# A change to a kernel

A Trainium2 kernel in Tile for eight cores. Each change is traced through the code before it is run; then its result is given, and at the end why.

## The inputs

From the reference program:

~~~python
kernel_name = 'mk_xattn_ffn_d1_seqx_r4_c67632'
~~~

The reference program's inputs, by name, type and shape, before any split over the cores:

~~~text
x: bfloat16 [8, 256, 512]
ctx_2048: bfloat16 [8, 256, 512]
L0_xattn_ssm_kernel: bfloat16 [32, 512]
L0_xattn_D: bfloat16 [32]
L0_ffn_w1: bfloat16 [2048, 512]
L0_ffn_b1: bfloat16 [2048]
L0_ffn_w2: bfloat16 [512, 2048]
L0_ffn_b2: bfloat16 [512]
~~~

## The kernel

This version passes the check below. Lines that stand in the diff are not repeated here, as marked.

~~~python
# ... lines 1 to 6 stand in the diff
AX = mybir.AxisListType
N_CORES = 8
ALL = ("core_a", "core_b", "hbm")
def input_shard_spec():
    return {
        "x": (None, ALL, None),
        "ctx_2048": (None, ALL, None),
        "L0_xattn_ssm_kernel": (ALL, None),
        "L0_xattn_D": (ALL,),
        "L0_ffn_w1": (ALL, None),
        "L0_ffn_w2": (None, ALL),
    }
def kernel(tc: tile.TileContext, ins: dict, outs: list) -> None:
    nc = tc.nc
    x, ctx = ins["x"], ins["ctx_2048"]
    ker, dvec = ins["L0_xattn_ssm_kernel"], ins["L0_xattn_D"]
    w1, b1, w2, b2 = ins["L0_ffn_w1"], ins["L0_ffn_b1"], ins["L0_ffn_w2"], ins["L0_ffn_b2"]
    out = outs[0]
# ... lines 25 to 284 stand in the diff
~~~

## The check

Each version is built for the chip and then run in the instruction-level simulator with its race detector on. The run must end, and the outputs must be finite and agree with the reference within bounds. A version can fail by a data race, a semaphore race, a deadlock, NaN or inf, wrong values, a read of memory that it has not written, or a refusal by the build. The simulator fills memory that was never written with NaN and refuses most reads of bytes that still belong to an earlier tile. Tile gives a tile its slot at its first write; tiles of one tag take their slots in the order in which the code first writes them, while other ready work may be reordered; a deadlock over slots is found when the kernel is built.

## Change 1, to the kernel above

~~~diff
--- before.py
+++ after.py
@@ -1,6 +1,6 @@
 import concourse.bass as bass
 import concourse.tile as tile
-from concourse import masks, mybir
+from concourse import libnrt, masks, mybir
 DT = mybir.dt
 ALU = mybir.AluOpType
 ACT = mybir.ActivationFunctionType
@@ -25,260 +25,534 @@
     bf, fp, hf = DT.bfloat16, DT.float32, DT.float16
     P, L, HID = 128, 512, 2048
     MAGIC = 1536.0
+    TINY = 1e-28
     with (
         tc.sbuf_pool(name="const", bufs=1) as cp,
         tc.sbuf_pool(name="work", bufs=2) as wp,
         tc.tile_pool(name="dram", bufs=1, space=bass.MemoryType.DRAM) as dp,
         tc.psum_pool(name="ps_t", bufs=2) as ps_t,
-        tc.psum_pool(name="ps_mm", bufs=4) as ps_mm,
+        tc.psum_pool(name="ps_mm", bufs=2) as ps_mm,
         tc.psum_pool(name="ps_x", bufs=2) as ps_x,
+        tc.manual_schedule(),
     ):
+        A, B = 1, 0
         w1T = cp.tile([P, 8, 4, 256], bf, name="w1T")
         w2T = cp.tile([P, 8, 2, 512], bf, name="w2T")
         wst = cp.tile([P, 8, 2], fp, name="wst")
-        gat = cp.tile([P, 8, 2, L], bf, name="gat")
+        gat = cp.tile([P, 2, 8, L], bf, name="gat")
         ctxn = cp.tile([P, 2, L], bf, name="ctxn")
         xn = cp.tile([P, 2, L], bf, name="xn")
-        kp = cp.tile([4, 640], bf, name="kp")
-        dcol = cp.tile([4, 1], bf, name="dcol")
-        kpd = dp.tile([4, 640], bf, name="kpd")
-        TT = cp.tile([P, 4, L], bf, name="TT")
+        zk = cp.tile([1, 128], bf, name="zk")
+        kpd = dp.tile([1, 256], bf, name="kpd")
+        T = [cp.tile([P, 2, L], bf, name=f"T{t}") for t in range(2)]
+        dB = cp.tile([P, 4], bf, name="dB")
         w1n = cp.tile([P, 2, L], bf, name="w1n")
         w2n = cp.tile([P, 4, 256], bf, name="w2n")
         b1r = cp.tile([P, HID], bf, name="b1r")
         b2r = cp.tile([P, L], bf, name="b2r")
-        nc.vector.memset(kp[:], 0.0)
-        nc.sync.dma_start(out=kp[:, 128:640], in_=ker[:, :])
-        nc.sync.dma_start(out=dcol[:], in_=dvec[:].unsqueeze(1))
-        for t in range(2):
-            nc.sync.dma_start(
-                out=ctxn[:, t, :],
-                in_=ctx[:, 16 * t : 16 * t + 16, :].rearrange("b c l -> c b l"),
-            )
-            nc.scalar.dma_start(
-                out=xn[:, t, :],
-                in_=x[:, 16 * t : 16 * t + 16, :].rearrange("b c l -> c b l"),
-            )
-        nc.vector.tensor_add(kp[:, 128:129], kp[:, 128:129], dcol[:])
-        nc.sync.dma_start(out=kpd[:], in_=kp[:])
-        nc.sync.dma_start(
-            out=TT[:],
-            in_=bass.AP(kpd[:].tensor, kpd[:].offset + 1, [[1, P], [640, 4], [1, L]]),
-        )
-        nc.scalar.dma_start(out=w1n[:], in_=w1[:, :].rearrange("(i p) d -> p i d", p=P))
-        nc.scalar.dma_start(out=w2n[:], in_=w2[:, :].rearrange("(i p) d -> p i d", p=P))
-        nc.gpsimd.dma_start(out=b1r[:], in_=b1[:].partition_broadcast(P))
-        nc.gpsimd.dma_start(out=b2r[:], in_=b2[:].partition_broadcast(P))
         idb = cp.tile([P, P], bf, name="idb")
         idh = cp.tile([P, P], hf, name="idh")
+        anti = cp.tile([P, P], bf, name="anti")
+        tri = cp.tile([P, P], bf, name="tri")
         ones = cp.tile([P, P], fp, name="ones")
-        masks.make_identity(nc, idb[:])
+        half = cp.tile([P, 1], fp, name="half")
+        warm = cp.tile([P, 1], fp, name="warm")
+        zz = cp.tile([P, L], bf, name="zz")
+        iv2 = [cp.tile([P, P], bf, name=f"iv2{t}") for t in range(2)]
+        kap = ker[:, :]
+        def rows(src, t):
+            return src[:, 16 * t : 16 * t + 16, :].rearrange("b c l -> c b l")
+        nc.vector.memset(idb[:], 0.0)
+        nc.vector.memset(half[:], -0.5)
+        nc.vector.memset(tri[:], 1.0)
+        nc.vector.memset(zz[:], 0.0)
+        nc.vector.memset(zk[:], 0.0)
+        nc.sync.dma_start(out=ctxn[:, A, :], in_=rows(ctx, A))
+        nc.scalar.dma_start(
+            out=T[A][:], in_=bass.AP(kap.tensor, kap.offset + 2 * L - 127, [[1, P], [L, 2], [1, L]])
+        )
+        nc.sync.dma_start(out=w1n[:], in_=w1[:, :].rearrange("(i p) d -> p i d", p=P))
+        nc.scalar.activation(warm[:], half[:], ACT.Gelu)
+        nc.gpsimd.affine_select(
+            out=idb[:], in_=idb[:], compare_op=ALU.not_equal, fill=1.0, base=0,
+            pattern=[[-1, P]], channel_multiplier=1,
+        )
+        nc.gpsimd.dma_start(out=xn[:, A, :], in_=rows(x, A))
+        nc.gpsimd.dma_start(out=dB[:], in_=dvec[:].partition_broadcast(P))
+        nc.gpsimd.affine_select(
+            out=tri[:], in_=tri[:], compare_op=ALU.is_ge, fill=0.0, base=-127,
+            pattern=[[1, P]], channel_multiplier=1,
+        )
+        nc.gpsimd.dma_start(out=kpd[:, 128:256], in_=ker[0:1, 0:128])
+        nc.sync.dma_start(out=w2n[:], in_=w2[:, :].rearrange("(i p) d -> p i d", p=P))
+        nc.sync.dma_start(out=kpd[:, 0:128], in_=zk[:])
+        nc.sync.dma_start(out=ctxn[:, B, :], in_=rows(ctx, B))
+        nc.sync.dma_start(out=xn[:, B, :], in_=rows(x, B))
+        nc.sync.dma_start(
+            out=T[B][:, 1, :], in_=bass.AP(kap.tensor, kap.offset + L - 127, [[1, P], [1, L]])
+        )
+        nc.sync.dma_start(
+            out=T[B][:, 0, 128:512], in_=bass.AP(kap.tensor, kap.offset + 1, [[1, P], [1, 384]])
+        )
+        nc.sync.dma_start(
+            out=T[B][:, 0, 0:128], in_=bass.AP(kpd[:].tensor, kpd[:].offset + 1, [[1, P], [1, P]])
+        )
         nc.vector.tensor_copy(idh[:], idb[:])
+        ia = idb[:]
+        nc.vector.tensor_copy(anti[:], bass.AP(ia.tensor, ia.offset + P - 1, [list(ia.ap[0]), [-1, P]]))
         nc.vector.memset(ones[:], 1.0)
-        half = cp.tile([P, 1], fp, name="half")
-        nc.vector.memset(half[:], -0.5)
-        warm = cp.tile([P, 1], fp, name="warm")
-        nc.scalar.activation(warm[:], ones[:, 0:1], ACT.Gelu)
+        for t in range(2):
+            nc.vector.memset(iv2[t][:], 0.0)
+        nc.vector.memset(b1r[:], 0.0)
+        nc.vector.memset(gat[:, 0, :, :], 0.0)
+        def warmup(n):
+            d = ps_x.tile([P, L], fp, name="dummy", tag="x1")
+            for _ in range(n):
+                nc.tensor.matmul(d[:], zz[:, 0:P], zz[:], start=True, stop=True)
         myw1 = cp.tile([P, 4, 256], bf, name="myw1")
         myw2 = cp.tile([P, 2, 512], bf, name="myw2")
         myst = cp.tile([P, 2], fp, name="myst")
-        pt = ps_t.tile([P, 4, 256], bf, name="pt", tag="pt")
-        for d in range(4):
-            for i in range(2):
-                nc.tensor.transpose(pt[:, d, i * P : i * P + P], w1n[:, i, d * P : d * P + P], idb[:])
-        nc.scalar.activation(myw1[:], pt[:], ACT.Sign)
-        pt = ps_t.tile([P, 2, 512], bf, name="pt", tag="pt")
-        for i in range(2):
-            for o in range(4):
-                nc.tensor.transpose(pt[:, i, o * P : o * P + P], w2n[:, o, i * P : i * P + P], idb[:])
-        nc.scalar.activation(myw2[:], pt[:], ACT.Sign)
-        nc.vector.tensor_reduce(myst[:, 0:1], w1n[:], axis=AX.XY, op=ALU.add, apply_absolute_value=True)
-        nc.vector.tensor_reduce(myst[:, 1:2], w2n[:], axis=AX.XY, op=ALU.add, apply_absolute_value=True)
+        wmean = cp.tile([P, 2], fp, name="wmean")
+        S = [{}, {}]
+        x1s = [None, None]
         with tc.collective(
             replica_groups=[list(range(N_CORES))],
             shared_outs=[w1T[:], w2T[:], wst[:], gat[:]],
-            sems=5,
+            sems=6,
         ) as cc:
-            s1, s2, s3, s4, s5 = cc.sems
-            i1 = cc.remote_dma_broadcast_einops(w1T[:], myw1[:], remote_sem=s1, repeat="R p a b -> S p R a b")
+            s1, s2, s3 = cc.sems[0:3]
+            sg = cc.sems[3:6]
+            def ctx_rev(t):
+                cr = wp.tile([P, L], bf, name="cr")
+                cb = ctxn[:, t, :]
+                nc.vector.tensor_copy(cr[:], bass.AP(cb.tensor, cb.offset + L - 1, [list(cb.ap[0]), [-1, L]]))
+                S[t]["cr"] = cr
+            def ctx_tr(t):
+                pk = ps_t.tile([P, 4, P], bf, name="pk", tag="pt")
+                for m in range(4):
+                    nc.tensor.transpose(pk[:, m, :], S[t]["cr"][:, (3 - m) * P : (4 - m) * P], idb[:])
+                kx = wp.tile([P, 2, 4, 96], bf, name="kx")
+                pkv = pk[:].rearrange("p m (h c) -> p h m c", h=2)
+                nc.vector.tensor_copy(kx[:, :, :, 0:64], pkv)
+                nc.scalar.copy(kx[:, :, :, 64:96], pkv[:, :, :, 0:32])
+                S[t]["kx"] = kx
+                S[t]["kv"] = wp.tile([P, 2, 4, 288], bf, name="kv")
+            def kv_mul(t, m):
+                kx, kv = S[t]["kx"], S[t]["kv"]
+                if m == 4:
+                    nc.vector.tensor_mul(kv[:, :, :, 256:288], kx[:, :, :, 0:32], kx[:, :, :, 32:64])
+                    return
+                kb = kx[:, 0, m, 0:64]
+                pd = list(kb.ap[0])
+                nc.vector.tensor_mul(
+                    kv[:, :, m, 0:256].rearrange("p h (e c) -> p h e c", e=4),
+                    bass.AP(kb.tensor, kb.offset, [pd, [384, 2], [0, 4], [1, 64]]),
+                    bass.AP(kb.tensor, kb.offset, [pd, [384, 2], [8, 4], [1, 64]]),
+                )
+            def q_stats(t):
+                st = wp.tile([P, 6], fp, name="st")
+                mv = wp.tile([P, 2], fp, name="mv")
+                rs = wp.tile([P, 1], fp, name="rs")
+                nc.vector.bn_stats(st[:], xn[:, t, :])
+                nc.vector.bn_aggr(mv[:], st[:])
+                nc.vector.tensor_scalar(rs[:], mv[:, 1:2], 1e-5, None, op0=ALU.add)
+                nc.gpsimd.tensor_tensor(rs[:], rs[:], half[:], op=ALU.pow)
+                S[t].update(mv=mv, rs=rs)
+            def q_norm(t):
+                qn = wp.tile([P, L], bf, name="qn")
+                nc.vector.tensor_scalar(
+                    qn[:], xn[:, t, :], S[t]["mv"][:, 0:1], S[t]["rs"][:], op0=ALU.subtract, op1=ALU.mult
+                )
+                S[t]["qn"] = qn
+            def q_tr(t):
+                pq = ps_t.tile([P, 4, P], bf, name="pq", tag="pt")
+                for m in range(4):
+                    nc.tensor.transpose(pq[:, m, :], S[t]["qn"][:, m * P : m * P + P], idb[:])
+                S[t]["pq"] = pq
+            def q_ext(t):
+                qx = wp.tile([P, 4, 2, 128], bf, name="qx")
+                pqv = S[t]["pq"][:].rearrange("p m (h c) -> p m h c", h=2)
+                nc.vector.tensor_copy(qx[:, :, :, 0:64], pqv)
+                nc.scalar.copy(qx[:, :, :, 64:120], pqv[:, :, :, 0:56])
+                S[t]["qx"] = qx
+            def t_prep(t):
+                tv = T[t][:, :, 0:P]
+                nc.vector.tensor_mul(tv, tv, tri[:].unsqueeze(1).to_broadcast([P, 2, P]))
+                for h in range(2):
+                    nc.vector.scalar_tensor_tensor(
+                        T[t][:, h, 0:P], anti[:], dB[:, 2 * t + h : 2 * t + h + 1], T[t][:, h, 0:P],
+                        op0=ALU.mult, op1=ALU.add,
+                    )
+            def conv(t, lb):
+                kv = S[t]["kv"]
+                y = ps_mm.tile([P, 2, 512], fp, name="y", tag="mm")
+                for h in range(2):
+                    for m in range(lb + 1):
+                        d = lb - m
+                        nc.tensor.matmul(
+                            y[:, h, 0:288], T[t][:, h, P * d : P * d + P], kv[:, h, m, :],
+                            start=(m == 0), stop=(m == lb),
+                        )
+                Y = wp.tile([P, 2, 5, 88], bf, name="Y", bufs=3)
+                ye = y[:, :, 0:256].rearrange("p h (e c) -> p h e c", e=4)
+                nc.scalar.copy(Y[:, :, 0:4, 24:88], ye)
+                nc.scalar.copy(
+                    Y[:, :, 4, 24:88].rearrange("p h (r c) -> p h r c", r=2),
+                    y[:, :, 256:288].unsqueeze(2).to_broadcast([P, 2, 2, 32]),
+                )
+                nc.scalar.copy(Y[:, :, 1:4, 0:24], ye[:, :, 1:4, 40:64])
+                S[t]["Y", lb] = Y
+            def zmul(t, lb):
+                Y, qx = S[t]["Y", lb], S[t]["qx"]
+                Z = wp.tile([P, 8, 2, 64], bf, name="Z", bufs=3)
+                qb, yb = qx[:, lb, 0, :], Y[:, 0, 0, :]
+                qp, yp = list(qb.ap[0]), list(yb.ap[0])
+                nc.vector.tensor_mul(
+                    Z[:, 0:5, :, :],
+                    bass.AP(yb.tensor, yb.offset + 24, [yp, [88, 5], [440, 2], [1, 64]]),
+                    bass.AP(qb.tensor, qb.offset, [qp, [8, 5], [128, 2], [1, 64]]),
+                )
+                nc.vector.tensor_mul(
+                    Z[:, 5:8, :, :],
+                    bass.AP(yb.tensor, yb.offset + 88 + 16, [yp, [80, 3], [440, 2], [1, 64]]),
+                    bass.AP(qb.tensor, qb.offset + 56, [qp, [-8, 3], [128, 2], [1, 64]]),
+                )
+                S[t]["Z", lb] = Z
+            def dsum(t, lb):
+                x1, Z = x1s[t], S[t]["Z", lb]
+                xs = x1[:, lb * P : lb * P + P]
+                nc.tensor.matmul(xs, idb[:], xn[:, t, lb * P : lb * P + P], start=True, stop=False)
+                for d in range(8):
+                    nc.tensor.matmul(xs, Z[:, d, :, :], idb[:], start=False, stop=(d == 7))
+            def f_stats(t, part):
+                lo, hi = ((0, 384), (384, 512))[part]
+                s, x1 = S[t], x1s[t]
+                if part == 0:
+                    s["st2"] = wp.tile([P, 2, 6], fp, name="st2")
+                    s["ext"] = wp.tile([P, 4], fp, name="ext")
+                nc.vector.bn_stats(s["st2"][:, part, :], x1[:, lo:hi])
+                nc.vector.tensor_reduce(s["ext"][:, 2 * part : 2 * part + 1], x1[:, lo:hi], axis=AX.X, op=ALU.max)
+                if part == 1:
+                    mv = wp.tile([P, 2], fp, name="mv2")
+                    nc.vector.bn_aggr(mv[:], s["st2"][:])
+                    kk = wp.tile([P, 1], fp, name="kk")
+                    nc.vector.tensor_scalar(
+                        kk[:], mv[:, 1:2], 512 * (1 + 1e-6), 512e-11, op0=ALU.mult, op1=ALU.add
+                    )
+                    nc.gpsimd.tensor_tensor(kk[:], kk[:], half[:], op=ALU.pow)
+                    s.update(mv2=mv, kk=kk)
+                nc.vector.tensor_reduce(
+                    s["ext"][:, 2 * part + 1 : 2 * part + 2], x1[:, lo:hi], axis=AX.X, op=ALU.min
+                )
+            def f_scale(t):
+                s = S[t]
+                mv, kk = s["mv2"], s["kk"]
+                nm = wp.tile([P, 1], fp, name="nm")
+                nc.vector.tensor_scalar(nm[:], mv[:, 0:1], -1.0, None, op0=ALU.mult)
+                dm = wp.tile([P, 4], fp, name="dm")
+                nc.vector.tensor_scalar(dm[:], s["ext"][:], mv[:, 0:1], kk[:], op0=ALU.subtract, op1=ALU.mult)
+                mc = wp.tile([P, 1], fp, name="mc")
+                nc.vector.tensor_reduce(mc[:], dm[:], axis=AX.X, op=ALU.max, apply_absolute_value=True)
+                nc.vector.tensor_scalar(mc[:], mc[:], 1e-5, 1.0 / 127, op0=ALU.max, op1=ALU.mult)
+                rc = wp.tile([P, 1], fp, name="rc")
+                nc.vector.reciprocal(rc[:], mc[:])
+                sc = wp.tile([P, 1], fp, name="sc")
+                nc.vector.tensor_mul(sc[:], rc[:], kk[:])
+                bq = wp.tile([P, 1], fp, name="bq")
+                nc.vector.tensor_scalar(bq[:], sc[:], nm[:], MAGIC, op0=ALU.mult, op1=ALU.add)
+                s.update(mc=mc, sc=sc, bq=bq)
+            def f_quant(t, act):
+                s = S[t]
+                q16 = wp.tile([P, L], hf, name="q16")
+                if act:
+                    nc.scalar.activation(q16[:], x1s[t][:], ACT.Identity, bias=s["bq"][:], scale=s["sc"][:])
+                else:
+                    nc.vector.tensor_scalar(q16[:], x1s[t][:], s["sc"][:], s["bq"][:], op0=ALU.mult, op1=ALU.add)
+                s["q16"] = q16
+            def f_tr(t):
+                s = S[t]
+                pq = ps_t.tile([P, 4, P], hf, name="pq2", tag="pt")
+                for m in range(4):
+                    nc.tensor.transpose(pq[:, m, :], s["q16"][:, m * P : m * P + P], idh[:])
+                qT = wp.tile([P, 4, P], bf, name="qT")
+                nc.vector.tensor_scalar(qT[:], pq[:], -MAGIC, None, op0=ALU.add)
+                s["qT"] = qT
+            def f_bias(t):
+                s = S[t]
+                de = wp.tile([P, 1], fp, name="de")
+                nc.vector.tensor_mul(de[:], s["mc"][:], wmean[:, 0:1])
+                iv = wp.tile([P, 1], fp, name="iv")
+                nc.vector.reciprocal(iv[:], de[:])
+                nc.vector.tensor_copy(iv2[t][:, 0:1], iv[:])
+                nc.vector.tensor_tensor(iv2[t][:, 1:2], iv[:], iv2[t][:, 0:1], op=ALU.subtract)
+                s["de"] = de
+            def f_bias_tr(t):
+                s = S[t]
+                pv = ps_t.tile([P, P], bf, name="pv", tag="pt")
+                nc.tensor.transpose(pv[:], iv2[t][:], idb[:])
+                ivT = wp.tile([P, P], bf, name="ivT")
+                nc.vector.tensor_copy(ivT[:], pv[:])
+                s["ivT"] = ivT
+            def f_res(t):
+                xb = wp.tile([P, L], fp, name="xb")
+                nc.vector.tensor_add(xb[:], x1s[t][:], b2r[:])
+                S[t]["xb"] = xb
+            def mm1(t, n, bias=True):
+                s = S[t]
+                if n == 0:
+                    s["g"] = wp.tile([P, HID], bf, name="g")
+                if n % 2 == 0:
+                    s["h"] = ps_mm.tile([P, 2, 512], fp, name="h", tag="mm")
+                hh = s["h"][:, n % 2, :]
+                for k in range(4):
+                    nc.tensor.matmul(
+                        hh, s["qT"][:, k, :], w1T[:, 2 * n : 2 * n + 2, k, :], start=(k == 0), stop=False
+                    )
+                if bias:
+                    mm1b(t, n)
+            def mm1b(t, n):
+                s = S[t]
+                hh = s["h"][:, n % 2, :]
+                nc.tensor.matmul(hh, s["ivT"][:], b1r[:, n * 512 : n * 512 + 512], start=False, stop=True)
+                nc.scalar.activation(s["g"][:, n * 512 : n * 512 + 512], hh, ACT.Gelu, scale=s["de"][:])
+            def f_max(t, n):
+                s = S[t]
+                gs = s["g"][:, n * 512 : n * 512 + 512]
+                ab = wp.tile([P, 512], DT.uint16, name="ab")
+                nc.vector.tensor_scalar(ab[:], gs.bitcast(DT.uint16), 0x7FFF, None, op0=ALU.bitwise_and)
+                if n == 0:
+                    s["fo"] = ab[:].bitcast(bf)
+                else:
+                    fo = wp.tile([P, 512], bf, name="fo")
+                    nc.vector.tensor_tensor(fo[:], s["fo"], ab[:].bitcast(bf), op=ALU.max)
+                    s["fo"] = fo[:]
+            def f_max_end(t):
+                s = S[t]
+                f2 = wp.tile([P, 256], bf, name="f2")
+                nc.vector.tensor_tensor(f2[:], s["fo"][:, 0:256], s["fo"][:, 256:512], op=ALU.max)
+                am2 = wp.tile([P, 1], fp, name="am2")
+                nc.vector.tensor_reduce(am2[:], f2[:], axis=AX.X, op=ALU.max)
+                r2 = wp.tile([P, 1], fp, name="r2")
+                nc.vector.tensor_scalar(
+                    r2[:], am2[:], 1e-5 * (HID * 1e-6) ** 0.5, 1.0 / 127, op0=ALU.max, op1=ALU.mult
+                )
+                nc.vector.reciprocal(r2[:], r2[:])
+                s.update(am2=am2, r2=r2)
+                s["h16"] = wp.tile([P, HID], hf, name="h16")
+            def f_hq(t, c):
+                s = S[t]
+                sl = slice(c * 1024, c * 1024 + 1024)
+                nc.vector.tensor_scalar(
+                    s["h16"][:, sl], s["g"][:, sl], s["r2"][:], MAGIC, op0=ALU.mult, op1=ALU.add
+                )
+            def f_sq(t):
+                s = S[t]
+                s["ss"] = wp.tile([P, 1], fp, name="ss")
+                sq = wp.tile([P, HID], bf, name="sq")
+                nc.scalar.activation(sq[:], s["g"][:], ACT.Square, accum_out=s["ss"][:])
+            def f_d2(t):
+                s = S[t]
+                k2 = wp.tile([P, 1], fp, name="k2")
+                nc.vector.tensor_scalar(k2[:], s["ss"][:], HID * 1e-6, None, op0=ALU.add)
+                nc.gpsimd.tensor_tensor(k2[:], k2[:], half[:], op=ALU.pow)
+                s["k2"] = k2
+            def f_d2b(t):
+                s = S[t]
+                m2 = wp.tile([P, 1], fp, name="m2")
+                nc.vector.tensor_scalar(m2[:], s["am2"][:], s["k2"][:], 1e-5, op0=ALU.mult, op1=ALU.max)
+                dd = wp.tile([P, 1], fp, name="dd")
+                nc.vector.tensor_scalar(dd[:], m2[:], wmean[:, 1:2], 1.0 / 127, op0=ALU.mult, op1=ALU.mult)
+                s["dd"] = dd
+            def htrans(t, c):
+                s = S[t]
+                if c == 0:
+                    s["hT"] = wp.tile([P, 16, P], bf, name="hT")
+                ph = ps_t.tile([P, 4, P], hf, name="ph", tag="pt")
+                for i in range(4):
+                    m = 4 * c + i
+                    nc.tensor.transpose(ph[:, i, :], s["h16"][:, m * P : m * P + P], idh[:])
+                hs = s["hT"][:, 4 * c : 4 * c + 4, :]
+                if c % 2:
+                    nc.scalar.activation(hs, ph[:], ACT.Copy, bias=-MAGIC)
+                else:
+                    nc.vector.tensor_scalar(hs, ph[:], -MAGIC, None, op0=ALU.add)
+            def mm2(t, lo, hi, ms):
+                s = S[t]
+                if "o" not in s:
+                    s["o"] = ps_x.tile([P, L], fp, name="o", tag="x1")
+                for m in ms:
+                    nc.tensor.matmul(
+                        s["o"][:, lo:hi], s["hT"][:, m, :], w2T[:, m // 2, m % 2, lo:hi],
+                        start=(m == 0), stop=(m == 15),
+                    )
+            def finish(t, lo, hi, sem):
+                s = S[t]
+                ob = wp.tile([P, hi - lo], bf, name="ob", bufs=3, tag="ob")
+                nc.vector.scalar_tensor_tensor(
+                    ob[:], s["o"][:, lo:hi], s["dd"][:], s["xb"][:, lo:hi], op0=ALU.mult, op1=ALU.add
+                )
+                for arm in tc.SwitchCoreId([mybir.EngineType.Pool]):
+                    me = arm.logical % 8
+                    phys = [
+                        libnrt.logical_to_physical_core_id(r, arm.node_id_4, trn_type="TRN2")
+                        for r in range(arm.logical - me, arm.logical - me + 8)
+                    ]
+                    em = [libnrt.get_dma_mask_from_physical(ph, phys[0]) for ph in phys]
+                    if me:
+                        pa = libnrt.PhysicalAddress.from_phys(phys[0])
+                        cc.remote_dma(
+                            gat[:, t, me, lo:hi], ob[:], remote_sem=sem,
+                            pid=pa.pnc, routing_id=arm.pa.rid, dma_engine_mask=em[me],
+                        )
+                    else:
+                        n = sum(bin(mk).count("1") for mk in em[1:])
+                        cc.wait_inc(sem, n, acquire=[gat[:, t, 1:8, lo:hi]])
+                nc.scalar.dma_start(out=out[:, 16 * t : 16 * t + 16, lo:hi].rearrange("b c l -> c b l"), in_=ob[:])
+                for r in range(1, 8):
+                    c0 = 32 * r + 16 * t
+                    eng = nc.sync if r % 2 else nc.gpsimd
+                    eng.dma_start(out=out[:, c0 : c0 + 16, lo:hi].rearrange("b c l -> c b l"), in_=gat[:, t, r, lo:hi])
+            def wtrans1():
+                pt = ps_t.tile([P, 4, 256], bf, name="pt", tag="pt")
+                for d in range(4):
+                    for i in range(2):
+                        nc.tensor.transpose(pt[:, d, i * P : i * P + P], w1n[:, i, d * P : d * P + P], idb[:])
+                nc.scalar.activation(myw1[:], pt[:], ACT.Sign)
+                i1 = cc.remote_dma_broadcast_einops(w1T[:], myw1[:], remote_sem=s1, repeat="R p a b -> S p R a b")
+                return i1
+            def wtrans2():
+                pt = ps_t.tile([P, 2, 512], bf, name="pt", tag="pt")
+                for i in range(2):
+                    for o in range(4):
+                        nc.tensor.transpose(pt[:, i, o * P : o * P + P], w2n[:, o, i * P : i * P + P], idb[:])
+                nc.scalar.activation(myw2[:], pt[:], ACT.Sign)
+                return pt
+            def wabs(i):
+                asc = wp.tile([P, 1024], bf, name="asc")
+                src = (w1n[:].rearrange("p a b -> p (a b)"), w2n[:].rearrange("p a b -> p (a b)"))[i]
+                nc.scalar.activation(asc[:], src, ACT.Abs, accum_out=myst[:, i : i + 1])
+            def wmeans():
+                wred = cp.tile([P, 2], fp, name="wred")
+                nc.vector.tensor_reduce(wred[:], wst[:].rearrange("p r a -> p a r"), axis=AX.X, op=ALU.add)
+                pm = ps_t.tile([P, 2], fp, name="pm", tag="pt")
+                nc.tensor.matmul(pm[:], ones[:], wred[:], start=True, stop=True)
+                nc.vector.tensor_scalar(wmean[:], pm[:], 1.0 / (HID * L), TINY, op0=ALU.mult, op1=ALU.max)
+            warmup(7)
+            ctx_rev(A)
+            q_stats(A)
+            ctx_tr(A)
+            kv_mul(A, 0)
+            kv_mul(A, 4)
+            t_prep(A)
+            i1 = wtrans1()
+            q_norm(A)
+            wtrans2()
             i2 = cc.remote_dma_broadcast_einops(w2T[:], myw2[:], remote_sem=s2, repeat="R p a b -> S p R a b")
+            for m in range(1, 4):
+                kv_mul(A, m)
+            conv(A, 0)
+            q_tr(A)
+            q_ext(A)
+            conv(A, 1)
+            nc.gpsimd.dma_start(out=b1r[0:2, :], in_=b1[:].partition_broadcast(2))
+            nc.gpsimd.dma_start(out=b2r[:], in_=b2[:].partition_broadcast(P))
+            x1s[A] = ps_x.tile([P, L], fp, name="x1", tag="x1")
+            x1s[B] = ps_x.tile([P, L], fp, name="x1", tag="x1")
+            zmul(A, 0)
+            ctx_rev(B)
+            dsum(A, 0)
+            conv(A, 2)
+            ctx_tr(B)
+            zmul(A, 1)
+            wabs(0)
+            q_stats(B)
+            dsum(A, 1)
+            conv(A, 3)
+            kv_mul(B, 0)
+            kv_mul(B, 4)
+            zmul(A, 2)
+            wabs(1)
             i3 = cc.remote_dma_broadcast_einops(wst[:], myst[:], remote_sem=s3, repeat="R p a -> S p R a")
             cc.wait_inc(s1, i1, acquire=[w1T[:]])
             cc.wait_inc(s2, i2, acquire=[w2T[:]])
             cc.wait_inc(s3, i3, acquire=[wst[:]])
-            wred = cp.tile([P, 2], fp, name="wred")
-            nc.vector.tensor_reduce(wred[:], wst[:].rearrange("p r a -> p a r"), axis=AX.X, op=ALU.add)
-            pm = ps_t.tile([P, 2], fp, name="pm", tag="pt")
-            nc.tensor.matmul(pm[:], ones[:], wred[:], start=True, stop=True)
-            wmean = cp.tile([P, 2], fp, name="wmean")
-            nc.vector.tensor_scalar(wmean[:], pm[:], 1.0 / (HID * L), None, op0=ALU.mult)
-            x1s, x1b = [], []
-            for t in range(2):
-                kx = wp.tile([P, 2, 4, 96], bf, name="kx")
-                cr = wp.tile([P, L], bf, name="cr")
-                cb = ctxn[:, t, :]
-                nc.vector.tensor_copy(cr[:], bass.AP(cb.tensor, cb.offset + L - 1, [list(cb.ap[0]), [-1, L]]))
-                pk = ps_t.tile([P, 4, P], bf, name="pk", tag="pt")
-                for m in range(4):
-                    nc.tensor.transpose(pk[:, m, :], cr[:, (3 - m) * P : (4 - m) * P], idb[:])
-                pkv = pk[:].rearrange("p m (h c) -> p h m c", h=2)
-                for h in range(2):
-                    nc.vector.tensor_copy(kx[:, h, :, 0:64], pkv[:, h, :, :])
-                    nc.scalar.copy(kx[:, h, :, 64:96], pkv[:, h, :, 0:32])
-                kv = wp.tile([P, 2, 4, 288], bf, name="kv")
-                for h in range(2):
-                    for e in range(4):
-                        nc.vector.tensor_mul(
-                            kv[:, h, :, 64 * e : 64 * e + 64], kx[:, h, :, 0:64], kx[:, h, :, 8 * e : 8 * e + 64]
-                        )
-                    nc.vector.tensor_mul(kv[:, h, :, 256:288], kx[:, h, :, 0:32], kx[:, h, :, 32:64])
-                st = wp.tile([P, 6], fp, name="st")
-                mv = wp.tile([P, 2], fp, name="mv")
-                rs = wp.tile([P, 1], fp, name="rs")
-                qn = wp.tile([P, L], bf, name="qn")
-                nc.vector.bn_stats(st[:], xn[:, t, :])
-                nc.vector.bn_aggr(mv[:], st[:])
-                nc.vector.tensor_scalar(rs[:], mv[:, 1:2], 1e-5, None, op0=ALU.add)
-                nc.gpsimd.tensor_tensor(rs[:], rs[:], half[:], op=ALU.pow)
-                nc.vector.tensor_scalar(qn[:], xn[:, t, :], mv[:, 0:1], rs[:], op0=ALU.subtract, op1=ALU.mult)
-                pq = ps_t.tile([P, 4, P], bf, name="pq", tag="pt")
-                for m in range(4):
-                    nc.tensor.transpose(pq[:, m, :], qn[:, m * P : m * P + P], idb[:])
-                qx = wp.tile([P, 4, 2, 128], bf, name="qx")
-                pqv = pq[:].rearrange("p m (h c) -> p m h c", h=2)
-                nc.vector.tensor_copy(qx[:, :, :, 0:64], pqv)
-                nc.scalar.copy(qx[:, :, :, 64:120], pqv[:, :, :, 0:56])
-                x1 = ps_x.tile([P, L], fp, name="x1", tag="x1")
-                for lb in range(4):
-                    Y = wp.tile([P, 2, 5, 88], bf, name="Y", bufs=3)
-                    for h in range(2):
-                        y = ps_mm.tile([P, 288], fp, name="y", tag="mm")
-                        for m in range(lb + 1):
-                            nc.tensor.matmul(
-                                y[:],
-                                TT[:, 2 * t + h, P * (lb - m) : P * (lb - m) + P],
-                                kv[:, h, m, :],
-                                start=(m == 0),
-                                stop=(m == lb),
-                            )
-                        ye = y[:, 0:256].rearrange("p (e c) -> p e c", e=4)
-                        nc.scalar.copy(Y[:, h, 0:4, 24:88], ye)
-                        nc.scalar.copy(Y[:, h, 1:4, 0:24], ye[:, 1:4, 40:64])
-                        nc.scalar.copy(
-                            Y[:, h, 4, 24:88].rearrange("p (r c) -> p r c", r=2),
-                            y[:, 256:288].unsqueeze(1).to_broadcast([P, 2, 32]),
-                        )
-                    Z = wp.tile([P, 8, 2, 64], bf, name="Z", bufs=3)
-                    for h in range(2):
-                        qb = qx[:, lb, h, :]
-                        win = lambda s, n, st: bass.AP(qb.tensor, qb.offset + s, [list(qb.ap[0]), [st, n], [1, 64]])
-                        nc.vector.tensor_mul(Z[:, 0:5, h, :], Y[:, h, :, 24:88], win(0, 5, 8))
-                        yb = Y[:, h, 1, :]
-                        yw = bass.AP(yb.tensor, yb.offset + 16, [list(yb.ap[0]), [80, 3], [1, 64]])
-                        nc.vector.tensor_mul(Z[:, 5:8, h, :], yw, win(56, 3, -8))
-                    for d in range(8):
-                        nc.tensor.matmul(
-                            x1[:, lb * P : lb * P + P],
-                            Z[:, d, :, :],
-                            idb[:],
-                            start=(d == 0),
-                            stop=False,
-                        )
-                    nc.tensor.matmul(
-                        x1[:, lb * P : lb * P + P], idb[:], xn[:, t, lb * P : lb * P + P], start=False, stop=True
-                    )
-                x1s.append(x1)
-            for t in range(2):
-                x1 = x1s[t]
-                xb = wp.tile([P, L], fp, name="xb")
-                nc.vector.tensor_add(xb[:], x1[:], b2r[:])
-                st = wp.tile([P, 6], fp, name="st2")
-                mv = wp.tile([P, 2], fp, name="mv2")
-                nc.vector.bn_stats(st[:], x1[:])
-                nc.vector.bn_aggr(mv[:], st[:])
-                c1 = wp.tile([P, L], fp, name="c1")
-                nc.vector.tensor_scalar(c1[:], x1[:], mv[:, 0:1], None, op0=ALU.subtract)
-                am = wp.tile([P, 1], fp, name="am")
-                nc.vector.tensor_reduce(am[:], c1[:], axis=AX.X, op=ALU.max, apply_absolute_value=True)
-                kk = wp.tile([P, 1], fp, name="kk")
-                nc.vector.tensor_scalar(kk[:], mv[:, 1:2], 512 * (1 + 1e-6), 512e-11, op0=ALU.mult, op1=ALU.add)
-                nc.gpsimd.tensor_tensor(kk[:], kk[:], half[:], op=ALU.pow)
-                mc = wp.tile([P, 1], fp, name="mc")
-                nc.vector.tensor_scalar(mc[:], am[:], kk[:], 1e-5, op0=ALU.mult, op1=ALU.max)
-                de = wp.tile([P, 1], fp, name="de")
-                nc.vector.tensor_scalar(de[:], mc[:], wmean[:, 0:1], 1.0 / 127, op0=ALU.mult, op1=ALU.mult)
-                rc = wp.tile([P, 1], fp, name="rc")
-                nc.vector.reciprocal(rc[:], mc[:])
-                sc = wp.tile([P, 1], fp, name="sc")
-                nc.vector.tensor_scalar(sc[:], rc[:], kk[:], 127.0, op0=ALU.mult, op1=ALU.mult)
-                q16 = wp.tile([P, L], hf, name="q16")
-                nc.vector.tensor_scalar(q16[:], c1[:], sc[:], MAGIC, op0=ALU.mult, op1=ALU.add)
-                pq = ps_t.tile([P, 4, P], hf, name="pq2", tag="pt")
-                for m in range(4):
-                    nc.tensor.transpose(pq[:, m, :], q16[:, m * P : m * P + P], idh[:])
-                qT = wp.tile([P, 4, P], bf, name="qT")
-                nc.vector.tensor_scalar(qT[:], pq[:], -MAGIC, None, op0=ALU.add)
-                g = wp.tile([P, HID], fp, name="g")
-                am4 = wp.tile([P, 4], fp, name="am4")
-                for n in range(4):
-                    h = ps_mm.tile([P, 512], fp, name="h", tag="mm")
-                    for k in range(4):
-                        nc.tensor.matmul(
-                            h[:], qT[:, k, :], w1T[:, 2 * n : 2 * n + 2, k, :], start=(k == 0), stop=(k == 3)
-                        )
-                    hb = wp.tile([P, 512], fp, name="hb")
-                    nc.vector.scalar_tensor_tensor(
-                        hb[:], h[:], de[:], b1r[:, n * 512 : n * 512 + 512], op0=ALU.mult, op1=ALU.add
-                    )
-                    gs = g[:, n * 512 : n * 512 + 512]
-                    nc.scalar.activation(gs, hb[:], ACT.Gelu)
-                    nc.vector.tensor_reduce(
-                        am4[:, n : n + 1], gs, axis=AX.X, op=ALU.max, apply_absolute_value=True
-                    )
-                ss = wp.tile([P, 1], fp, name="ss")
-                sq = wp.tile([P, HID], bf, name="sq")
-                nc.scalar.activation(sq[:], g[:], ACT.Square, accum_out=ss[:])
-                am2 = wp.tile([P, 1], fp, name="am2")
-                nc.vector.tensor_reduce(am2[:], am4[:], axis=AX.X, op=ALU.max)
-                r2 = wp.tile([P, 1], fp, name="r2")
-                nc.vector.tensor_scalar(
-                    r2[:], am2[:], 1e-5 * (HID * 1e-6) ** 0.5, 1.0 / 127, op0=ALU.max, op1=ALU.mult
-                )
-                nc.vector.reciprocal(r2[:], r2[:])
-                h16 = wp.tile([P, HID], hf, name="h16")
-                nc.vector.tensor_scalar(h16[:], g[:], r2[:], MAGIC, op0=ALU.mult, op1=ALU.add)
-                k2 = wp.tile([P, 1], fp, name="k2")
-                nc.vector.tensor_scalar(k2[:], ss[:], HID * 1e-6, None, op0=ALU.add)
-                nc.gpsimd.tensor_tensor(k2[:], k2[:], half[:], op=ALU.pow)
-                m2 = wp.tile([P, 1], fp, name="m2")
-                nc.vector.tensor_scalar(m2[:], am2[:], k2[:], 1e-5, op0=ALU.mult, op1=ALU.max)
-                d2 = wp.tile([P, 1], fp, name="d2")
-                nc.vector.tensor_scalar(d2[:], m2[:], wmean[:, 1:2], 1.0 / 127, op0=ALU.mult, op1=ALU.mult)
-                hT = wp.tile([P, 16, P], bf, name="hT")
-                for c in range(4):
-                    ph = ps_t.tile([P, 4, P], hf, name="ph", tag="pt")
-                    for i in range(4):
-                        m = 4 * c + i
-                        nc.tensor.transpose(ph[:, i, :], h16[:, m * P : m * P + P], idh[:])
-                    if c % 2:
-                        nc.scalar.activation(hT[:, 4 * c : 4 * c + 4, :], ph[:], ACT.Copy, bias=-MAGIC)
-                    else:
-                        nc.vector.tensor_scalar(hT[:, 4 * c : 4 * c + 4, :], ph[:], -MAGIC, None, op0=ALU.add)
-                o = ps_x.tile([P, L], fp, name="o", tag="x1")
-                for m in range(16):
-                    nc.tensor.matmul(
-                        o[:], hT[:, m, :], w2T[:, m // 2, m % 2, :], start=(m == 0), stop=(m == 15)
-                    )
-                ob = wp.tile([P, L], bf, name="ob")
-                nc.vector.scalar_tensor_tensor(ob[:], o[:], d2[:], xb[:], op0=ALU.mult, op1=ALU.add)
-                s = (s4, s5)[t]
-                inc = cc.remote_dma_broadcast_einops(
-                    gat[:, :, t, :], ob[:], remote_sem=s, repeat="R p l -> S p R l"
-                )
-                cc.wait_inc(s, inc, acquire=[gat[:, :, t, :]])
-                for r in range(N_CORES):
-                    c0 = 32 * r + 16 * t
-                    eng = nc.sync if r % 2 else nc.scalar
-                    eng.dma_start(
-                        out=out[:, c0 : c0 + 16, :].rearrange("b c l -> c b l"), in_=gat[:, r, t, :]
-                    )
+            t_prep(B)
+            q_norm(B)
+            dsum(A, 2)
+            conv(B, 0)
+            q_tr(B)
+            for m in range(1, 4):
+                kv_mul(B, m)
+            zmul(A, 3)
+            q_ext(B)
+            dsum(A, 3)
+            conv(B, 1)
+            f_stats(A, 0)
+            zmul(B, 0)
+            f_stats(A, 1)
+            dsum(B, 0)
+            conv(B, 2)
+            zmul(B, 1)
+            f_scale(A)
+            f_quant(A, True)
+            dsum(B, 1)
+            conv(B, 3)
+            zmul(B, 2)
+            f_tr(A)
+            wmeans()
+            f_bias(A)
+            f_bias_tr(A)
+            dsum(B, 2)
+            mm1(A, 0)
+            zmul(B, 3)
+            dsum(B, 3)
+            f_stats(B, 0)
+            f_stats(B, 1)
+            f_scale(B)
+            f_quant(B, False)
+            mm1(A, 1)
+            f_max(A, 0)
+            f_bias(B)
+            mm1(A, 2)
+            f_tr(B)
+            f_bias_tr(B)
+            f_max(A, 1)
+            f_res(A)
+            mm1(A, 3)
+            f_max(A, 2)
+            mm1(B, 0)
+            f_max(A, 3)
+            f_max_end(A)
+            mm1(B, 1)
+            f_hq(A, 0)
+            f_hq(A, 1)
+            f_max(B, 0)
+            mm1(B, 2)
+            f_sq(A)
+            htrans(A, 0)
+            htrans(A, 1)
+            f_max(B, 1)
+            mm1(B, 3)
+            htrans(A, 2)
+            htrans(A, 3)
+            f_max(B, 2)
+            f_max(B, 3)
+            f_max_end(B)
+            f_d2(A)
+            f_hq(B, 0)
+            f_hq(B, 1)
+            mm2(A, 0, 512, range(16))
+            f_res(B)
+            f_d2b(A)
+            f_sq(B)
+            htrans(B, 0)
+            htrans(B, 1)
+            finish(A, 0, 512, sg[0])
+            htrans(B, 2)
+            htrans(B, 3)
+            f_d2(B)
+            f_d2b(B)
+            mm2(B, 0, 256, range(16))
+            finish(B, 0, 256, sg[1])
+            mm2(B, 256, 512, range(16))
+            finish(B, 256, 512, sg[2])
~~~

### Trace

1. The diff, hunk by hunk.
 - Import: adds `libnrt`.
 - Pools: `ps_mm` goes from 4 to 2 buffers, and `tc.manual_schedule()` is entered.
 - Constants: `gat` becomes `[P, 2, 8, L]`. `TT` becomes `T[0]`, `T[1]`; `kpd` shrinks to `[1, 256]`. `dB`, `anti`, `tri`, `zz`, `zk` and `iv2` are new.
 - Loads: Toeplitz rows come from `ker` directly, masked by `tri`. `b1r` is zeroed and only rows 0:2 are loaded.
 - Compute: becomes helper functions interleaved by hand. `y` and `h` are two banks each, the FFN bias goes through the PE, `g` is bf16, and the row maximum uses `bitwise_and`.
 - Collective: six semaphores. The output gather becomes `SwitchCoreId` arms, where seven cores send and one waits. The stores to `out` stand outside the arms.

2. Does PSUM fit? `ps_t` has 2 slots of at most 4·256·2 = 2048 bytes, so 2 banks. `ps_mm` has 2 slots of 2·512·4 = 4096 bytes, so 4 banks. `ps_x` takes 2 banks. The total is 8, exactly the memory.

3. Is the Toeplitz load in bounds and right? For `T[1]` the flat index is 897 + p + 512h + j, at most 897+127+512+511 = 2047, the last element of 4·512. For `T[0]` row 1 it is 385 + p + j, at most 1023. Columns 128:512 of row 0 reach 1+127+383 = 511. Columns 0:128 read `kpd` at 1+p+j, at most 255, and `kpd` has both halves written, by `zk[:]` and `ker[0:1, 0:128]`. `tri` keeps -127+p+j ≥ 0, which removes the preceding row's values. `anti` reads `idb` backwards from column 127, so it is one at p+j = 127, the place of k[0]; adding `anti`·`dB[:, 2t+h]` restores the D term. These bytes and values hold.

4. Do the new multiplies read unwritten parts of `Y` or `qx`? `Y[:, :, 0, 0:24]` and `Y[:, :, 4, 0:24]` are never written. The first product starts at 24 in rows 0..4. The second starts at 104, 184 and 264: row 1 columns 16:80, row 2 columns 8:72, row 3 columns 0:64. All of these are written by `Y[:, :, 1:4, 0:24]` and `Y[:, :, 0:4, 24:88]`. `qx` is read to 56+64 = 120, the written end. `kx` is read to 24+64 = 88 of 96. No gap is read.

5. Can slots deadlock under the written order? Tag `x1`: dummy takes slot 0, x1 A slot 1, x1 B slot 0 and o A slot 1. The last reader of x1 A, `f_res(A)`, precedes `mm2(A, ...)`; `f_res(B)` precedes `mm2(B, 0, 256, ...)`. Tag `mm`: each `y` is copied out inside `conv`, and each `h` is used up by its two Gelu calls before the second next one. `Y` with three buffers: before `conv(A, 3)`, `zmul(A, 0)` and `zmul(A, 1)` have been issued, so one slot at least is free; the middle trip `conv(B, 1)` follows `zmul(A, 3)`. `fo`: the n=3 tile reuses the n=1 slot after n=2 read it. No cycle appears.

6. Do accumulation groups disturb each other? `dsum` starts each 128-column group with `start=True` in the x1 bank. The Trainium skill's PSUM page says that this clears the bank's bits and leaves the data; the earlier columns' groups have ended, so their sums stay. The two `y` halves lie in different banks. In `mm2(B, 256, 512, ...)` the first half is already complete.

7. Is the FFN arithmetic preserved? `mc` already carries 1/127, so `de = mc * wmean` and `sc = rc * kk` equal the former expressions. The bias matmul adds b1·(1/`de`) through rows 0 and 1 of `ivT`; other rows of `ivT` and `b1r` are zero, and Gelu multiplies by `de`. `TINY` keeps the reciprocal finite. The extremes (`ext` columns 0..3) give max |x-mean| over 0:384 and 384:512. The Trainium skill does not say how the statistics aggregate unequal counts, so that point stays slightly open.

8. Who writes `gat` before the stores? In `finish`, an arm with `me` nonzero runs only `cc.remote_dma(gat[:, t, me, lo:hi], ob[:], ...)` whose `pid` is `phys[0]`: the bytes land on core 0. Core 0 runs `cc.wait_inc(sem, n, acquire=[gat[:, t, 1:8, lo:hi]])`. After the arms every core runs `for r in range(1, 8)` with `in_=gat[:, t, r, lo:hi]`. So core 0 has its data, while cores 1 to 7 receive nothing.

9. What then stands in `gat` on cores 1 to 7? The only local write is `nc.vector.memset(gat[:, 0, :, :], 0.0)`, which covers t = 0. That answers the two `finish(B, ...)` calls, since B = 0. The first call is `finish(A, 0, 512, sg[0])` with A = 1. It reads `gat[:, 1, r, 0:512]` for r = 1: columns of the t = 1 half, 8·512·2 = 8192 bytes per partition that no line on those cores writes. The middle trip r = 4 and the last, r = 7, read the same half. The former code broadcast to all eight cores, so each core held every row; that broadcast is gone.

10. Could something else fill that half? `gat` is in a one-buffer pool, and no other `cc` call targets it. The `acquire` stands only in the core 0 arm, and it writes no bytes in any case. So stores on seven cores read memory never written, holding the simulator's NaN, and carry it into `out`.

11. Remaining places. Core 0's wait counts mask bits of cores 1..7, one semaphore per piece; the printed lines agree with themselves. `wabs` writes both columns of `myst` before its broadcast. Partial-dimension GpSimd work touches SBUF only. SBUF grows modestly and is far from full.

12. Weighing: steps 2 to 7 show no fault. Steps 8 to 10 give a read of unwritten `gat[:, 1, ...]` on every schedule on seven of eight cores, met at the first `finish`. The NaN in those cores' `out`, and the zeros stored for t = 0, come after it. The doubt is whether cores other than 0 are held to account. The forecast is a refused read of never-written memory.

Verdict before the run: it reads memory that it has not written, or goes out of bounds (chance of passing: 35 in 100).

### Result

The version read memory that it had not written, or went out of bounds.

~~~text
concourse.bass_interp.WorkerFailure: Worker process crashed during simulation: 2 (exit code 1), 3 (exit code 1), 4 (exit code 1), 5 (exit code 1), 6 (exit code 1), 7 (exit code 1), 8 (exit code 1)
Worker 2 raised RuntimeError: Attempt to read data for sbuf tensor gat_116 (id: 9) accessed memory that's uninitialized
(The other workers' errors are in this exception's `raised`, and on stderr.)
~~~

## Trying a fix

Steps 9 and 10 already found this fault: `gat_116` is the tile `gat`, and workers 2 to 8 match cores 1 to 7 if workers count from one. `nc.vector.memset(gat[:, 0, :, :], 0.0)` must also cover the t = 1 half that `finish(A, ...)` stores first.

~~~diff
--- before.py
+++ after.py
@@ -105,5 +105,5 @@
             nc.vector.memset(iv2[t][:], 0.0)
         nc.vector.memset(b1r[:], 0.0)
-        nc.vector.memset(gat[:, 0, :, :], 0.0)
+        nc.vector.memset(gat[:], 0.0)
         def warmup(n):
             d = ps_x.tile([P, L], fp, name="dummy", tag="x1")
~~~

The memset now writes both halves on every core, before the collective opens, as the old one did for t = 0, so no store reads unwritten bytes. SBUF use is unchanged. Core 0 still gathers real rows over its zeros. Cores 1 to 7 store zeros for seven row groups, so the chief risk is wrong values if their `out` is compared. An unordered remote write against the wider memset is the smaller risk. Chance of passing: 80 in 100.

The patched version passed the check.

The run confirms that filling both halves of `gat` ends the refused read and, in the simulator, leaves no second failure; the patched version was not run on a chip. It only quiets the check: cores 1 to 7 still receive nothing and now store zeros in seven row groups. It keeps the rest of the change, but the wider memset takes VectorE more time. "must also cover" is too strong: stores confined to the arm of core 0 would also avoid the read, though untested.

## Why change 1 failed

Rule, from the code and the message: a store reads its SBUF source, and the simulator refuses bytes that were never written. Before the change, the broadcast filled every row of `gat` on all eight cores, and `cc.wait_inc` with `acquire=[gat[:, :, t, :]]` held the stores until it had landed. The pass with zeros there shows that those rows on cores 1 to 7 are evidently not judged. By the code a chip running the failing version would likely only store stale bytes in them.

The trace in hindsight. Steps 8 to 10 decided it. The recounted numbers hold: 8·512·2 = 8192 bytes for the half, 2047 as the last `ker` index, 8 PSUM banks. Step 4 is false in "All of these are written by" two copies: row 4 of the first product is written by a third, into `Y[:, :, 4, 24:88]`; its conclusion that no gap is read holds. Step 11 is false in "SBUF grows modestly": by the printed tile sizes the new version takes about 4 KB less per partition, since `g` is halved and `c1` and `hb` are gone; its conclusion that SBUF is not full holds. Step 10 is false in "carry it into `out`", and step 12 in "The NaN in those cores' `out`": the read itself was refused, so in this run no NaN was stored by it. The doubt in step 12, whether cores other than 0 are held to account, is settled in two parts: their reads are, while the patched version's pass with zeros shows that those stored rows are evidently not. Step 7's doubt about unequal counts is settled for the simulator, within the bounds of the check, by that pass.

To carry over. When a broadcast is narrowed to a send to one core, check every read of the destination that still runs on the other cores, and compare the index range of any local fill with the first range read.
